# A change to a kernel

A Trainium2 kernel in Tile for eight cores. Each change is traced through the code before it is run; then its result is given, and at the end why.

## The inputs

From the reference program:

~~~python
kernel_name = 'mk_flamingo_gated_d1_seqx_r8_813b7c'
~~~

The reference program's inputs, by name, type and shape, before any split over the cores:

~~~text
x: bfloat16 [128, 64, 128]
ctx_1024: bfloat16 [128, 64, 128]
g_xattn: bfloat16 [1]
g_ffn: bfloat16 [1]
L0_xattn_Wq: bfloat16 [128, 128]
L0_xattn_bq: bfloat16 [128]
L0_xattn_Wk: bfloat16 [128, 128]
L0_xattn_bk: bfloat16 [128]
L0_xattn_Wv: bfloat16 [128, 128]
L0_xattn_bv: bfloat16 [128]
L0_xattn_Wo: bfloat16 [128, 128]
L0_xattn_bo: bfloat16 [128]
L0_ffn_Wr: bfloat16 [8, 128]
L0_ffn_A: bfloat16 [8, 64, 128]
L0_ffn_Bw: bfloat16 [8, 128, 64]
~~~

## The kernel

This version passes the check below.

~~~python
import contextlib
import random
import concourse.bass as bass
import concourse.tile as tile
from concourse import mybir
from concourse.libnrt import PhysicalAddress, get_dma_mask_from_physical, logical_to_physical_core_id
BF = mybir.dt.bfloat16
F32 = mybir.dt.float32
U32 = mybir.dt.uint32
AF = mybir.ActivationFunctionType
OP = mybir.AluOpType
ET = mybir.EngineType
EPS = 1e-5
WARM = 6
FILL = 0.6
ROUNDS = 300
UNITS = tuple(([g], ["X", "B1", "C", "S0a", "S0b", "S1a", "S1b"]) for g in range(4))
SC = 8.0 ** -0.5
LIM = 43.0
COUNT = 1023.5
I32 = mybir.dt.int32
def input_shard_spec() -> dict[str, tuple]:
    ax = ("core_a", "core_b", "hbm")
    return {"x": (ax, None, None), "ctx_1024": (ax, None, None)}
class Plan:
    LAT = {"PE": 200, "ACT": 150, "DVE": 140, "POOL": 150}
    SAME = {"PE": 0, "ACT": 143, "DVE": 127, "POOL": 100}
    def __init__(self):
        self.ops, self.avail, self.cand, self.assign = [], {}, {}, {}
    def op(self, engs, fn, r=(), w=(), bias=0):
        self.ops.append((engs, fn, tuple(r), tuple(w), bias))
    def analyse(self):
        n = len(self.ops)
        preds = [set() for _ in range(n)]
        last_w, readers = {}, {}
        rel = [0.0] * n
        uses = {}
        for i, (_, _, r, w, _) in enumerate(self.ops):
            for k in set(r + w):
                if k[0] == "@":
                    uses.setdefault(k, []).append(i)
            for k in r:
                if k in last_w:
                    preds[i].add(last_w[k])
                rel[i] = max(rel[i], self.avail.get(k, 0))
                readers.setdefault(k, []).append(i)
            for k in w:
                if k in last_w:
                    preds[i].add(last_w[k])
                preds[i].update(j for j in readers.get(k, ()) if j != i)
                last_w[k], readers[k] = i, []
            preds[i].discard(i)
        succ = [[] for _ in range(n)]
        for i in range(n):
            for j in preds[i]:
                succ[j].append(i)
        prio = [0.0] * n
        for i in reversed(range(n)):
            c = min(self.ops[i][0].values())
            prio[i] = c + 150 + max((prio[j] for j in succ[i]), default=0)
        self.n, self.preds, self.succ, self.rel = n, [tuple(p) for p in preds], succ, rel
        self.prio = [p + self.ops[i][4] for i, p in enumerate(prio)]
        self.first = {u[0]: k for k, u in uses.items()}
        self.uses = {k: len(u) for k, u in uses.items()}
        self.of = [[k for k in set(o[2] + o[3]) if k[0] == "@"] for o in self.ops]
    def schedule(self, prio, free, window):
        n, preds, succ, ops = self.n, self.preds, self.succ, self.ops
        left = [len(p) for p in preds]
        fin, eng_of, order = [0.0] * n, [None] * n, []
        base, assign, remain, last = {}, {}, dict(self.uses), {}
        bank = {}
        def enter(i):
            base[i] = [(e, c, max([self.rel[i]] + [fin[j] + (self.SAME if eng_of[j] == e else self.LAT)[eng_of[j]] for j in preds[i]]))
                       for e, c in ops[i][0].items()]
        def pick(k):
            return min((max(bank.get(b, 0) for b in c), j) for j, c in enumerate(self.cand[k]))
        for i in range(n):
            if not left[i]:
                enter(i)
        free = dict(free)
        while base:
            best, t0 = [], 1e18
            for i, alts in base.items():
                lo = 0
                if i in self.first:
                    lo = pick(self.first[i])[0]
                    if lo > 1e9:
                        continue
                end, t, e, c = min((max(free[e], b, lo) + c, max(free[e], b, lo), e, c) for e, c, b in alts)
                best.append((t, i, e, c))
                if t < t0:
                    t0 = t
            if not best:
                return None
            t, i, e, c = max((b for b in best if b[0] <= t0 + window), key=lambda b: (prio[b[1]], -b[1]))
            fin[i], eng_of[i] = t + c, e
            free[e] = t + c
            order.append((t, len(order), i, e))
            del base[i]
            if i in self.first:
                k = self.first[i]
                assign[k] = self.cand[k][pick(k)[1]]
                for b in assign[k]:
                    bank[b] = 1e10
            for k in self.of[i]:
                remain[k] -= 1
                last[k] = max(last.get(k, 0), t + c + self.LAT[e])
                if not remain[k]:
                    for b in assign[k]:
                        bank[b] = last[k]
            for j in succ[i]:
                left[j] -= 1
                if not left[j]:
                    enter(j)
        return fin, sorted(order), assign
    def search(self, free, goal, rounds, seed=1):
        self.analyse()
        rng = random.Random(seed)
        best = None
        cur = list(self.prio)
        for k in range(rounds):
            amp, frac = (rng.choice((300, 1000, 3000)), rng.choice((0.02, 0.05, 0.15))) if k else (0, 0)
            prio = [p + (rng.gauss(0, amp) if rng.random() < frac else 0) for p in cur]
            got = self.schedule(prio, free, rng.choice((0, 40, 100, 200)) if k else 40)
            if got is None:
                continue
            val = goal(got[0], self)
            if best is None or val <= best[0]:
                best, cur = (val, got), prio
        return best
    def emit(self, free, goal, rounds, seed=1):
        val, (fin, order, assign) = self.search(free, goal, rounds, seed)
        self.assign.update(assign)
        pe = free["PE"]
        for t, _, i, e in order:
            if e == "PE":
                for _ in range(int(max(0, t - pe - 60) * FILL / 214)):
                    self.filler()
                pe = self.fin(t, i, e)
            self.ops[i][1](e)
        return val
    def fin(self, t, i, e):
        return t + self.ops[i][0][e]
def kernel(tc: tile.TileContext, ins: dict, outs: list) -> None:
    nc = tc.nc
    out = outs[0]
    x_in = ins["x"].rearrange("b s d -> (b s) d").rearrange("(g p u) d -> p g (u d)", p=128, u=2)
    c_in = ins["ctx_1024"].rearrange("b s d -> (b s) d").rearrange("(g p u) d -> p g (u d)", p=128, u=2)
    with contextlib.ExitStack() as es:
        const = es.enter_context(tc.sbuf_pool(name="const", bufs=1))
        work = es.enter_context(tc.sbuf_pool(name="work", bufs=2))
        nc.scalar.preload_act_table_set("natural_log_exp_and_others")
        x = const.tile([128, 4, 256], BF, name="x")
        ctx = const.tile([128, 4, 256], BF, name="ctx")
        W = {n: const.tile([128, 128], BF, name=n) for n in ("Wq", "Wk", "Wv", "Wo")}
        bcol = const.tile([128, 3], BF, name="bcol")
        bo_bc = const.tile([128, 128], BF, name="bo_bc")
        g_bc = const.tile([128, 2], BF, name="g_bc")
        Wr = const.tile([128, 128], BF, name="Wr")
        A = const.tile([128, 4, 128], BF, name="A")
        Bn = const.tile([128, 8, 64], BF, name="Bn")
        nc.sync.dma_start(out=x[:, 0, :], in_=x_in[:, 0, :])
        nc.sync.dma_start(out=ctx[:, 0, :], in_=c_in[:, 0, :])
        for n in ("Wk", "Wq"):
            nc.sync.dma_start(out=W[n][:], in_=ins["L0_xattn_" + n][:, :])
        nc.sync.dma_start(out=ctx[:, 1, :], in_=c_in[:, 1, :])
        nc.sync.dma_start(out=x[:, 1, :], in_=x_in[:, 1, :])
        nc.sync.dma_start(out=W["Wv"][:], in_=ins["L0_xattn_Wv"][:, :])
        nc.sync.dma_start(out=ctx[:, 2:4, :], in_=c_in[:, 2:4, :])
        nc.sync.dma_start(out=x[:, 2:4, :], in_=x_in[:, 2:4, :])
        nc.sync.dma_start(out=W["Wo"][:], in_=ins["L0_xattn_Wo"][:, :])
        nc.sync.dma_start(out=A[:], in_=ins["L0_ffn_A"].rearrange("e r h -> (e r) h").rearrange("(c p) h -> p c h", p=128))
        nc.sync.dma_start(out=Bn[:], in_=ins["L0_ffn_Bw"].rearrange("e h r -> h e r"))
        ident = const.tile([128, 128], BF, name="ident")
        ones4 = const.tile([128, 2, 32], BF, name="ones4")
        ones = const.tile([128, 128], BF, name="ones")
        lsq = const.tile([128, 4, 256], F32, name="lsq")
        okt = const.tile([128, 4, 256], BF, name="okt")
        okp = const.tile([128, 1], BF, name="okp")
        flag = const.tile([1, 1], I32, name="flag")
        T = const.tile([64, 16, 64], F32, name="T")
        Tb = const.tile([64, 16, 64], BF, name="Tb")
        mx = const.tile([64, 16], F32, name="mx")
        sm = const.tile([64, 16], F32, name="sm")
        qs = const.tile([128, 64], BF, name="qs")
        ks = const.tile([128, 256], BF, name="ks")
        vs = const.tile([128, 2, 128], BF, name="vs")
        cc_bus = const.tile([128, 1024], BF, name="cc_bus")
        epsb = const.tile([128, 1], F32, name="epsb")
        mask = const.tile([128, 4], BF, name="mask")
        maskf = const.tile([128, 4, 64], BF, name="maskf")
        V4 = const.tile([128, 2, 16, 128], BF, name="V4")
        bf32 = const.tile([128, 3], F32, name="bf32")
        psM = es.enter_context(tc.psum_pool(name="psM", bufs=1))
        B1 = psM.tile([128, 512], F32, name="B1")
        B2 = psM.tile([128, 512], F32, name="B2")
        S = [psM.tile([128, 2, 512], F32, name="S%d" % i) for i in range(2)]
        C = psM.tile([128, 512], F32, name="C")
        X = psM.tile([128, 512], F32, name="X")
        P = [[const.tile([128, 2, 512], BF, name="P%d%d" % (i, j)) for j in range(2)] for i in range(2)]
        xT = const.tile([128, 1024], BF, name="xT")
        cT = const.tile([128, 1024], BF, name="cT")
        qT = const.tile([128, 1024], BF, name="qT")
        kT = const.tile([128, 1024], BF, name="kT")
        K4 = const.tile([128, 16, 4, 64], BF, name="K4")
        L = const.tile([128, 4, 256], F32, name="L")
        R = const.tile([128, 4, 256], F32, name="R")
        ctxT = const.tile([128, 1024], BF, name="ctxT")
        xln = const.tile([128, 8, 128], BF, name="xln")
        gt = const.tile([128, 2], F32, name="gt")
        th = const.tile([128, 2], F32, name="th")
        Wo1 = const.tile([128, 128], BF, name="Wo1")
        bmat = const.tile([128, 128], F32, name="bmat")
        bmat_b = const.tile([128, 128], BF, name="bmat_b")
        t2I = const.tile([128, 128], BF, name="t2I")
        AT = const.tile([128, 4, 128], BF, name="AT")
        BT = const.tile([128, 4, 128], BF, name="BT")
        WrT = const.tile([128, 8], BF, name="WrT")
        zT = const.tile([128, 1024], BF, name="zT")
        z = const.tile([128, 8, 128], BF, name="z")
        y = const.tile([128, 8, 128], BF, name="y")
        midg = const.tile([128, 4, 1024], BF, name="midg")
        every = const.tile([128, 8, 8, 128], BF, name="every")
        def small(name, shape, dt=F32):
            return [const.tile(shape, dt, name=name + str(i)) for i in range(4)]
        st1, mv1, rs1 = small("sa", [128, 2, 6]), small("ma", [128, 2, 2]), small("ra", [128, 2])
        st2, mv2, rs2, nb2 = small("sb", [128, 4, 6]), small("mb", [128, 4, 2]), small("rb", [128, 4]), small("nb", [128, 4])
        top, dl, ge, gm, gs = small("top", [64, 8]), small("dl", [64, 8]), small("ge", [64, 8]), small("gm", [64, 8]), small("gs", [64, 1])
        G, gT = small("G", [64, 8], BF), small("gT", [128, 4, 16])
        def bus(ap):
            return ap.rearrange("p (g u b s) -> p g b u s", u=2, b=4, s=32)
        def nat(ap):
            return ap.rearrange("p (g b u s) -> p g b u s", u=2, b=4, s=32)
        xr = x[:].rearrange("p g (u d) -> p (g u) d", u=2)
        cr = ctx[:].rearrange("p g (u d) -> p (g u) d", u=2)
        wv = W["Wv"][:].rearrange("p (a h d) -> p a h d", h=2, d=8)
        kw = dict(skip_group_check=True)
        eng = {"DVE": nc.vector, "POOL": nc.gpsimd}
        def cols(g):
            return slice(256 * g, 256 * g + 256)
        def copy(e, out, in_):
            if e == "ACT":
                nc.scalar.copy(out=out, in_=in_)
            else:
                eng[e].tensor_copy(out=out, in_=in_)
        def copy_bias(e, out, in_, bias):
            if e == "ACT":
                nc.scalar.activation(out=out, in_=in_, func=AF.Identity, bias=bias)
            else:
                eng[e].tensor_scalar(out=out, in0=in_, scalar1=bias, scalar2=None, op0=OP.add)
        def stats(src, st, mv):
            for u in range(len(src)):
                nc.vector.bn_stats(out=st[:, u, :], in_=src[u])
            for u in range(len(src)):
                nc.vector.bn_aggr(out=mv[:, u, :], in_=st[:, u, :])
        def rstd(mv, rs, n):
            nc.scalar.activation(out=rs[:, 0:n], in_=mv[:, 0:n, 1], func=AF.Ln, bias=epsb[:])
            nc.scalar.activation(out=rs[:, 0:n], in_=rs[:, 0:n], func=AF.Exp, scale=-0.5)
        pl_ = Plan()
        op = pl_.op
        banks = {"B1": B1[:], "B2": B2[:], "C": C[:], "X": X[:], "S0a": S[0][:, 0, :], "S0b": S[0][:, 1, :], "S1a": S[1][:, 0, :], "S1b": S[1][:, 1, :]}
        def bank(k, n, bf=False):
            b = banks[pl_.assign[k][0]]
            return b.bitcast(BF)[:, 0:n] if bf else b[:, 0:n]
        def two(k):
            return S[0 if pl_.assign[k][0] == "S0a" else 1]
        def span(gl):
            return slice(256 * gl[0], 256 * gl[-1] + 256)
        def per_group(fn, gl, *aps):
            for i, g in enumerate(gl):
                fn(*[a[:, 256 * i:256 * i + 256] for a in aps])
        def transpose(src, gl, k):
            o = bank(k, 256 * len(gl), True)
            for t in range(2 * len(gl)):
                nc.tensor.transpose(out=o[:, t * 128:t * 128 + 128], in_=src[:, 2 * gl[0] + t, :], identity=ident[:])
        def unpermute(e, dst, gl, k):
            for i, g in enumerate(gl):
                copy(e, nat(dst[:, 256 * g:256 * g + 256])[:, 0], bus(bank(k, 256 * len(gl), True)[:, 256 * i:256 * i + 256])[:, 0])
        def proj(w, src, gl, k):
            nc.tensor.matmul(out=bank(k, 256 * len(gl)), lhsT=w[:], rhs=src[:, span(gl)], start=True, stop=True)
        def mask_k(g):
            nc.vector.tensor_tensor(
                out=K4[:, 4 * g:4 * g + 4, :, :].rearrange("p b j k -> p j b k"),
                in0=kT[:, cols(g)].rearrange("p (b k) -> p b k", b=4).unsqueeze(1).to_broadcast([128, 4, 4, 64]),
                in1=maskf[:].unsqueeze(2).to_broadcast([128, 4, 4, 64]), op=OP.mult)
        def xnorm(e, g, u):
            eng[e].tensor_scalar(out=xln[:, 2 * g + u, :], in0=xr[:, 2 * g + u, :], scalar1=mv1[g][:, u, 0:1],
                                 scalar2=rs1[g][:, u:u + 1], op0=OP.subtract, op1=OP.mult)
        def scores(g, cp):
            for b in range(4):
                for jj2 in range(2):
                    for ci in range(2):
                        c = 2 * cp + ci
                        o = (b * 2 + jj2) * 64
                        nc.tensor.matmul(out=two("@S%d%d" % (g, cp))[:, ci, o:o + 64],
                                         lhsT=K4[32 * c:32 * c + 32, 4 * g + b, 2 * jj2:2 * jj2 + 2, :].rearrange("p j k -> p (j k)"),
                                         rhs=qT[32 * c:32 * c + 32, 256 * g + 64 * b:256 * g + 64 * b + 64],
                                         start=True, stop=True, tile_position=(32 * c, 0))
        def mm_v(gl, k):
            o = bank(k, 256 * len(gl))
            for b in range(4 * len(gl)):
                s0 = 256 * gl[0] + 64 * b
                for h2 in range(2):
                    nc.tensor.matmul(out=o[64 * h2:64 * h2 + 64, b * 64:b * 64 + 64].rearrange("p (a d) -> p a d", d=8),
                                     lhsT=cT[:, s0:s0 + 64], rhs=wv[:, :, h2, :],
                                     start=True, stop=True, tile_position=(0, 64 * h2))
        def v_out(e, gl, h2, k):
            hp = slice(64 * h2, 64 * h2 + 64)
            v0 = V4[hp, 0, 4 * gl[0], 8 * h2:8 * h2 + 1]
            dst = bass.AP(v0.tensor, v0.offset, [v0.ap[0], [32, 16 * len(gl)], [16 * 128 + 16, 2], [1, 8]])
            copy(e, dst, bank(k, 256 * len(gl))[hp, :].rearrange("p (a j d) -> p a j d", j=2, d=8))
        def context(g):
            C = bank("@C%d" % g, 512)
            for jj2 in range(2):
                for c in range(4):
                    nc.tensor.matmul(out=C[32 * c:32 * c + 32, 256:512].rearrange("p (b q) -> p b q", b=4),
                                     lhsT=ones4[:, jj2, :],
                                     rhs=P[g % 2][c // 2][:, c % 2, :].rearrange("p (b j q) -> p b j q", b=4, j=2)[:, :, jj2, :],
                                     start=jj2 == 0, stop=jj2 == 1, tile_position=(0, 32 * c))
            for b in range(4):
                for jj2 in range(2):
                    for c in range(4):
                        o = (b * 2 + jj2) * 64
                        nc.tensor.matmul(out=C[32 * c:32 * c + 32, b * 64:b * 64 + 64],
                                         lhsT=V4[:, jj2, 4 * g + b, 32 * c:32 * c + 32],
                                         rhs=P[g % 2][c // 2][:, c % 2, o:o + 64],
                                         start=jj2 == 0, stop=jj2 == 1, tile_position=(0, 32 * c))
        def normalise(g):
            C = bank("@C%d" % g, 512)
            nc.vector.tensor_tensor(out=bus(ctxT[:, cols(g)])[:, 0], in0=nat(C[:, 0:256])[:, 0], in1=nat(R[:, g, :])[:, 0], op=OP.mult)
        def residual(gl, k):
            n = 256 * len(gl)
            o = bank(k, n)
            nc.tensor.matmul(out=o, lhsT=ident[:], rhs=x[:, gl[0]:gl[-1] + 1, :].rearrange("p g f -> p (g f)"), start=True, stop=False, **kw)
            nc.tensor.matmul(out=o.rearrange("p (a d) -> p a d", d=128), lhsT=ones[:], rhs=bmat_b[:].unsqueeze(1).to_broadcast([128, n // 128, 128]),
                             start=False, stop=False, **kw)
        def project(gl, g, k):
            for u in range(2):
                t = 2 * g + u
                o = 256 * (g - gl[0]) + 128 * u
                nc.tensor.matmul(out=bank(k, 512)[:, o:o + 128], lhsT=ctxT[:, t * 128:t * 128 + 128], rhs=Wo1[:], start=False, stop=False, **kw)
        def znorm(e, f, t, i, k):
            src = bank(k, 512)[:, 128 * i:128 * i + 128]
            if e == "ACT":
                nc.scalar.activation(out=z[:, t, :], in_=src, func=AF.Identity, scale=rs2[f][:, i:i + 1], bias=nb2[f][:, i:i + 1])
            else:
                eng[e].tensor_scalar(out=z[:, t, :], in0=src, scalar1=rs2[f][:, i:i + 1], scalar2=nb2[f][:, i:i + 1], op0=OP.mult, op1=OP.add)
        def logits(gl, k):
            for i, g in enumerate(gl):
                nc.tensor.matmul(out=bank(k, 8)[32 * i:32 * i + 32, :], lhsT=zT[:, 256 * g:256 * g + 128:4], rhs=WrT[:], start=True, stop=True, tile_position=(0, 32 * i))
        def gate_bc(f, gl, k):
            n = len(gl)
            sel = ident[0:32 * n, 0:32 * n:8].rearrange("p (g b) -> p g b", g=n).unsqueeze(2).to_broadcast([32 * n, n, 2, 4])
            for e in range(8):
                o = 64 * (e % 2)
                nc.tensor.matmul(out=bank(k, 32 * n)[o:o + 64, 8 * n * (e // 2):8 * n * (e // 2) + 8 * n].rearrange("p (g u b) -> p g u b", u=2, b=4),
                                 lhsT=G[f][0:32 * n, e:e + 1].to_broadcast([32 * n, 64]), rhs=sel, start=True, stop=True, tile_position=(0, o))
        def mid(gl, cl, k):
            n = 256 * len(gl)
            for i, c in enumerate(cl):
                nc.tensor.matmul(out=bank(k, 512)[:, n * i:n * i + n], lhsT=AT[:, c, :], rhs=zT[:, span(gl)], start=True, stop=True)
        def mid_gate(f, gl, cl, k):
            n = len(gl)
            for i, c in enumerate(cl):
                nc.vector.tensor_tensor(out=midg[:, c, span(gl)].rearrange("p (b s) -> p b s", s=32),
                                        in0=bank(k, 512)[:, 256 * n * i:256 * n * (i + 1)].rearrange("p (b s) -> p b s", s=32),
                                        in1=gT[f][:, c, 0:8 * n].unsqueeze(2).to_broadcast([128, 8 * n, 32]), op=OP.mult)
        def skip(gl, k):
            for i in range(2 * len(gl)):
                t = 2 * gl[0] + i
                nc.tensor.matmul(out=bank(k, 512)[:, 128 * i:128 * i + 128], lhsT=zT[:, t * 128:t * 128 + 128], rhs=t2I[:], start=False, stop=False, **kw)
        def up(gl, cl, k):
            for c in cl:
                for i in range(2 * len(gl)):
                    t = 2 * gl[0] + i
                    nc.tensor.matmul(out=bank(k, 512)[:, 128 * i:128 * i + 128], lhsT=midg[:, c, t * 128:t * 128 + 128], rhs=BT[:, c, :],
                                     start=False, stop=c == 3 and i == 2 * len(gl) - 1, **kw)
        pl_.avail.update(ident=2000, x0=2650, ctx0=3000, Wk=3350, Wq=3700, ctx1=4050, x1=4450, Wv=4700, ctx2=5250, ctx3=5250, x2=5650,
                         x3=5650, Wo=5800, A=6700, Bn=7400, bk=4250, bq=5200, bv=5500, Wr=6800, gg=6600, bo=7700)
        def act(n, sb=False, ptr=0):
            return n * 0.833 + (93 if sb else 50) + 93 * ptr
        def dve(n, rate=1, ptr=0):
            return n / 0.96 / rate + 66 + 60 * ptr
        def names(p, gl):
            return [p + str(g) for g in gl]
        def temp(k, c):
            pl_.cand[k] = [(b,) for b in c]
            return k
        def keys(gl, c):
            k1, k2 = temp("@kt%d" % gl[0], c), temp("@kp%d" % gl[0], c)
            n = 256 * len(gl)
            op({"PE": 40 + n * 0.417}, lambda e: transpose(cr, gl, k1), ["ident"] + names("ctx", gl), [k1])
            op({"ACT": act(n), "DVE": dve(n, 2)}, lambda e: unpermute(e, cT, gl, k1), [k1], names("cT", gl))
            op({"PE": 40 + n * 0.417}, lambda e: proj(W["Wk"], cT, gl, k2), ["Wk"] + names("cT", gl), [k2])
            op({"ACT": act(n, ptr=1), "DVE": dve(n, ptr=1)}, lambda e: copy_bias(e, kT[:, span(gl)], bank(k2, n), bf32[:, 1:2]), [k2, "fbk"], names("kT", gl))
            for g in gl:
                op({"DVE": 602}, lambda e, g=g: mask_k(g), ["kT%d" % g, "maskf"], ["K4%d" % g])
        def normed(g):
            op({"DVE": 554 + 60}, lambda e: stats([xr[:, 2 * g + u, :] for u in range(2)], st1[g], mv1[g]), ["x%d" % g], ["mv1%d" % g])
            op({"ACT": 430}, lambda e: rstd(mv1[g], rs1[g], 2), ["mv1%d" % g], ["rs1%d" % g])
            for u in range(2):
                op({"DVE": 223} if g == 0 else {"DVE": 223, "POOL": 763}, lambda e, u=u: xnorm(e, g, u), ["x%d" % g, "rs1%d" % g], ["xln%d%d" % (g, u)])
        def queries(gl, c):
            k1, k2 = temp("@qt%d" % gl[0], c), temp("@qp%d" % gl[0], c)
            n = 256 * len(gl)
            op({"PE": 40 + n * 0.417}, lambda e: transpose(xln, gl, k1), ["ident"] + ["xln%d%d" % (g, u) for g in gl for u in range(2)], [k1])
            op({"ACT": act(n), "DVE": dve(n, 2)}, lambda e: unpermute(e, xT, gl, k1), [k1], names("xT", gl))
            op({"PE": 40 + n * 0.417}, lambda e: proj(W["Wq"], xT, gl, k2), ["Wq"] + names("xT", gl), [k2])
            op({"ACT": act(n, ptr=1), "DVE": dve(n, ptr=1)}, lambda e: copy_bias(e, qT[:, span(gl)], bank(k2, n), bf32[:, 0:1]), [k2, "fbq"], names("qT", gl))
        def values(gl, c):
            k = temp("@v%d" % gl[0], c)
            n = 256 * len(gl)
            op({"PE": 50 + 106 * len(gl)}, lambda e: mm_v(gl, k), ["Wv"] + names("cT", gl), [k])
            for h2 in range(2):
                op({"ACT": act(n), "DVE": dve(n)}, lambda e, h2=h2: v_out(e, gl, h2, k), [k, "V4z"], ["V4%d%d" % (g, h2) for g in gl])
        def attend(g):
            for cp in range(2):
                Sn = ["@S%d%d" % (g, cp)]
                pl_.cand[Sn[0]] = [("S0a", "S0b"), ("S1a", "S1b")]
                op({"PE": 270}, lambda e, cp=cp: scores(g, cp), ["K4%d" % g, "qT%d" % g], Sn, bias=3000)
                op({"ACT": 904}, lambda e, cp=cp: nc.scalar.activation(out=P[g % 2][cp][:], in_=two("@S%d%d" % (g, cp))[:], func=AF.Exp, scale=SC),
                   Sn, ["P%d%d" % (g % 2, cp)], bias=3000)
        def combine(g):
            pl_.cand["@C%d" % g] = [("C",)]
            op({"PE": 520}, lambda e: context(g), ["ones4", "V4%d0" % g, "V4%d1" % g, "P%d0" % (g % 2), "P%d1" % (g % 2)], ["@C%d" % g])
            op({"ACT": 264}, lambda e: nc.scalar.activation(out=L[:, g, :], in_=bank("@C%d" % g, 512)[:, 256:512], func=AF.Ln), ["@C%d" % g], ["L%d" % g])
            op({"ACT": 307}, lambda e: nc.scalar.activation(out=R[:, g, :], in_=L[:, g, :], func=AF.Exp, scale=-1.0), ["L%d" % g], ["R%d" % g])
            op({"POOL": 818}, lambda e: nc.gpsimd.tensor_tensor(out=lsq[:, g, :], in0=L[:, g, :], in1=L[:, g, :], op=OP.mult), ["L%d" % g], ["cl%d" % g])
            op({"POOL": 1000}, lambda e: nc.gpsimd.tensor_scalar(out=okt[:, g, :], in0=lsq[:, g, :], scalar1=LIM * LIM, scalar2=None, op0=OP.is_le), ["cl%d" % g], ["ok%d" % g])
            op({"DVE": 335}, lambda e: normalise(g), ["@C%d" % g, "R%d" % g], ["ctxT%d" % g])
        def guard(c):
            k = temp("@guard", c)
            def count():
                for i in range(8):
                    nc.tensor.matmul(out=bank(k, 1), lhsT=okt[:].rearrange("p g f -> p (g f)")[:, 128 * i:128 * i + 128], rhs=ones[:, 0:1], start=i == 0, stop=i == 7)
            op({"PE": 260}, lambda e: count(), names("ok", range(4)), [k])
            op({"DVE": 70}, lambda e: nc.vector.tensor_scalar(out=okp[:], in0=bank(k, 1), scalar1=COUNT, scalar2=None, op0=OP.is_ge), [k], ["okp"])
            op({"PE": 60}, lambda e: nc.tensor.matmul(out=bank(k, 2)[0:1, 1:2], lhsT=okp[:], rhs=ones[:, 0:1], start=True, stop=True), ["okp"], [k])
            op({"DVE": 70}, lambda e: nc.vector.tensor_scalar(out=flag[:], in0=bank(k, 2)[0:1, 1:2], scalar1=127.5, scalar2=None, op0=OP.is_lt), [k], ["flag"])
        def safe_attention(i):
            s2 = S[0][:].rearrange("p a f -> p (a f)")
            nc.vector.tensor_copy(out=qs[:], in_=qT[:, bass.ds(i * 64, 64)])
            nc.vector.tensor_copy(out=ks[:], in_=K4[:, bass.ds(i, 1), :, :].rearrange("p o j k -> p (o j k)"))
            for jj2 in range(2):
                nc.vector.tensor_copy(out=vs[:, jj2, :], in_=V4[:, jj2, bass.ds(i, 1), :].rearrange("p o m -> p (o m)"))
            for c in range(4):
                nc.tensor.matmul(out=s2[0:64, 256 * c:256 * c + 256], lhsT=qs[32 * c:32 * c + 32, :], rhs=ks[32 * c:32 * c + 32, :],
                                 start=True, stop=True, tile_position=(32 * c, 0))
            s3 = s2[0:64, :].rearrange("p (h k) -> p h k", k=64)
            nc.vector.tensor_reduce(out=mx[:], in_=s3, axis=mybir.AxisListType.X, op=OP.max)
            nc.vector.tensor_tensor(out=T[:], in0=s3, in1=mx[:].unsqueeze(2).to_broadcast([64, 16, 64]), op=OP.subtract)
            nc.scalar.activation(out=T[:], in_=T[:], func=AF.Exp, scale=SC)
            nc.vector.tensor_reduce(out=sm[:], in_=T[:], axis=mybir.AxisListType.X, op=OP.add)
            nc.vector.reciprocal(out=sm[:], in_=sm[:])
            nc.vector.tensor_tensor(out=Tb[:], in0=T[:], in1=sm[:].unsqueeze(2).to_broadcast([64, 16, 64]), op=OP.mult)
            pt = S[1][:, 0, :].bitcast(BF)
            for h in range(8):
                nc.tensor.transpose(out=pt[:, 64 * h:64 * h + 64], in_=Tb[:, 2 * h:2 * h + 2, :].rearrange("p a k -> p (a k)"), identity=ident[0:64, 0:64])
            pb = P[0][0][:].rearrange("p a f -> p (a f)")
            nc.vector.tensor_copy(out=pb[:, 0:512], in_=pt[:, 0:512])
            for c in range(4):
                for jj2 in range(2):
                    nc.tensor.matmul(out=C[32 * c:32 * c + 32, 0:64], lhsT=vs[:, jj2, 32 * c:32 * c + 32],
                                     rhs=pb[:, 64 * (2 * c + jj2):64 * (2 * c + jj2) + 64], start=jj2 == 0, stop=jj2 == 1, tile_position=(0, 32 * c))
            nc.scalar.copy(out=cc_bus[:, bass.ds(i * 64, 64)], in_=C[:, 0:64])
        def redo():
            with tc.For_i(0, 16, 1) as i:
                safe_attention(i)
            for g in range(4):
                nc.vector.tensor_copy(out=bus(ctxT[:, cols(g)])[:, 0], in_=nat(cc_bus[:, cols(g)])[:, 0])
            pl_.ops.clear()
            ffn()
            for n, k in enumerate(pl_.cand):
                pl_.assign[k] = [["X", "B1", "C", "B2"][int(k[2])]] if k[1] == "x" else [["S0a", "S0b", "S1a", "S1b"][n % 4]]
            for engs, fn, _, _, _ in pl_.ops:
                fn(next(iter(engs)))
        def res(gl, k, c):
            temp(k, c)
            op({"PE": 40 + 214 * len(gl)}, lambda e: residual(gl, k), ["ident", "ones", "bmat_b"] + names("x", gl), [k])
        def ffn_in(f, gl, k, c):
            kz, kl, kg = temp("@z%d" % f, c), temp("@l%d" % f, c), temp("@g%d" % f, c)
            n, nt = 256 * len(gl), 2 * len(gl)
            F = str(f)
            for g in gl:
                op({"PE": 150}, lambda e, g=g: project(gl, g, k), ["ctxT%d" % g, "Wo1"], [k])
            op({"DVE": 273 * nt + 60}, lambda e: stats([bank(k, n)[:, 128 * i:128 * i + 128] for i in range(nt)], st2[f], mv2[f]), [k], ["mv2" + F])
            op({"ACT": 430}, lambda e: rstd(mv2[f], rs2[f], nt), ["mv2" + F], ["rs2" + F])
            op({"DVE": 73}, lambda e: nc.vector.scalar_tensor_tensor(out=nb2[f][:, 0:nt], in0=mv2[f][:, 0:nt, 0], scalar=-1.0, in1=rs2[f][:, 0:nt], op0=OP.mult, op1=OP.mult),
               ["rs2" + F, "mv2" + F], ["nb2" + F])
            for i in range(nt):
                op({"ACT": 344, "DVE": 319}, lambda e, i=i: znorm(e, f, 2 * gl[0] + i, i, k), [k, "nb2" + F], ["z%s%d" % (F, i)])
            op({"PE": 40 + n * 0.417}, lambda e: transpose(z, gl, kz), ["ident"] + ["z%s%d" % (F, i) for i in range(nt)], [kz])
            op({"ACT": act(n), "DVE": dve(n, 2)}, lambda e: copy(e, zT[:, span(gl)], bank(kz, n, True)), [kz], ["zT" + F])
            op({"PE": 60}, lambda e: logits(gl, kl), ["zT" + F, "WrT"], [kl])
            m = 32 * len(gl)
            op({"DVE": 77}, lambda e: nc.vector.max(out=top[f][0:m], in_=bank(kl, 8)[0:m, :]), [kl], ["top" + F])
            op({"DVE": 133}, lambda e: nc.vector.tensor_scalar(out=dl[f][0:m], in0=bank(kl, 8)[0:m, :], scalar1=top[f][0:m, 0:1], scalar2=None, op0=OP.subtract), [kl, "top" + F], ["dl" + F])
            op({"ACT": 100}, lambda e: nc.scalar.activation(out=ge[f][0:m], in_=dl[f][0:m], func=AF.Exp), ["dl" + F], ["ge" + F])
            op({"DVE": 138}, lambda e: nc.vector.scalar_tensor_tensor(out=gm[f][0:m], in0=bank(kl, 8)[0:m, :], scalar=top[f][0:m, 1:2], in1=ge[f][0:m], op0=OP.is_ge, op1=OP.mult,
                                                                     accum_out=gs[f][0:m]), [kl, "ge" + F, "top" + F], ["gm" + F])
            op({"DVE": 75}, lambda e: nc.vector.reciprocal(out=gs[f][0:m], in_=gs[f][0:m]), ["gm" + F], ["gr" + F])
            op({"DVE": 133}, lambda e: nc.vector.tensor_scalar(out=G[f][0:m], in0=gm[f][0:m], scalar1=gs[f][0:m, 0:1], scalar2=None, op0=OP.mult), ["gr" + F, "gm" + F], ["G" + F])
            op({"PE": 200}, lambda e: gate_bc(f, gl, kg), ["G" + F, "ident"], [kg])
            op({"ACT": act(4 * 8 * len(gl)), "DVE": dve(32 * len(gl))},
               lambda e: copy(e, gT[f][:, :, 0:8 * len(gl)], bank(kg, 32 * len(gl)).rearrange("p (c k) -> p c k", c=4)), [kg], ["gT" + F])
            op({"PE": 40 + 54 * nt}, lambda e: skip(gl, k), ["zT" + F, "t2I"], [k])
        def ffn_out(f, gl, k, parts, cb):
            F, n, nt = str(f), 256 * len(gl), 2 * len(gl)
            for cl in parts:
                kb = temp("@m%d%d" % (f, cl[0]), cb)
                m = n * len(cl)
                op({"PE": 40 + 0.417 * m}, lambda e, cl=cl, kb=kb: mid(gl, cl, kb), ["AT", "zT" + F], [kb])
                op({"DVE": len(cl) * dve(n)}, lambda e, cl=cl, kb=kb: mid_gate(f, gl, cl, kb), [kb, "gT" + F], ["mg%s%d" % (F, c) for c in cl])
                op({"PE": 40 + 54 * nt * len(cl)}, lambda e, cl=cl: up(gl, cl, k), ["BT"] + ["mg%s%d" % (F, c) for c in cl], [k])
            op({"ACT": act(n), "DVE": dve(n)}, lambda e: copy(e, y[:, 2 * gl[0]:2 * gl[-1] + 2, :].rearrange("p t d -> p (t d)"), bank(k, n)), [k], ["y" + F])
        def weights(c):
            kA, kB, kR = temp("@wa", c), temp("@wb", c), temp("@wr", c)
            op({"DVE": 70}, lambda e: nc.vector.tensor_scalar(out=gt[:], in0=g_bc[:], scalar1=20.0, scalar2=None, op0=OP.min), ["gg"], ["gt"])
            op({"ACT": 95}, lambda e: nc.scalar.activation(out=gt[:], in_=gt[:], func=AF.Exp, scale=2.0), ["gt"], ["gt"])
            op({"DVE": 70}, lambda e: nc.vector.tensor_scalar(out=gt[:], in0=gt[:], scalar1=1.0, scalar2=None, op0=OP.add), ["gt"], ["gt"])
            op({"DVE": 81}, lambda e: nc.vector.reciprocal(out=gt[:], in_=gt[:]), ["gt"], ["gt"])
            op({"DVE": 70}, lambda e: nc.vector.tensor_scalar(out=th[:], in0=gt[:], scalar1=-2.0, scalar2=1.0, op0=OP.mult, op1=OP.add), ["gt"], ["th"])
            op({"POOL": 574}, lambda e: eng[e].tensor_scalar(out=Wo1[:], in0=W["Wo"][:], scalar1=th[:, 0:1], scalar2=None, op0=OP.mult), ["Wo", "th"], ["Wo1"])
            op({"POOL": 400}, lambda e: eng[e].tensor_scalar(out=bmat[:], in0=bo_bc[:], scalar1=th[:, 0:1], scalar2=1.0 / 128, op0=OP.mult, op1=OP.mult), ["bo", "th"], ["bmat"])
            op({"DVE": 260}, lambda e: nc.vector.scalar_tensor_tensor(out=bmat_b[:], in0=Wo1[:], scalar=bf32[:, 2:3], in1=bmat[:], op0=OP.mult, op1=OP.add),
               ["Wo1", "bmat", "fbv"], ["bmat_b"])
            op({"POOL": 574}, lambda e: eng[e].tensor_scalar(out=t2I[:], in0=ident[:], scalar1=th[:, 1:2], scalar2=None, op0=OP.mult), ["ident", "th"], ["t2I"])
            def tr4(k, src):
                for c in range(4):
                    nc.tensor.transpose(out=bank(k, 512, True)[:, c * 128:c * 128 + 128], in_=src(c), identity=ident[:])
            op({"PE": 260}, lambda e: tr4(kA, lambda c: A[:, c, :]), ["A", "ident"], [kA])
            op({"ACT": 478, "DVE": 331}, lambda e: copy(e, AT[:].rearrange("p c k -> p (c k)"), bank(kA, 512, True)), [kA], ["AT"])
            op({"PE": 260}, lambda e: tr4(kB, lambda c: Bn[:].rearrange("p e r -> p (e r)")[:, c * 128:c * 128 + 128]), ["Bn", "ident"], [kB])
            op({"DVE": 392}, lambda e: nc.vector.tensor_scalar(out=BT[:].rearrange("p c k -> p (c k)"), in0=bank(kB, 512, True), scalar1=th[:, 1:2], scalar2=None, op0=OP.mult),
               [kB, "th"], ["BT"])
            op({"PE": 200}, lambda e: nc.tensor.transpose(out=bank(kR, 128, True), in_=Wr[:], identity=ident[:]), ["Wr", "ident"], [kR])
            op({"DVE": 69, "ACT": 60}, lambda e: copy(e, WrT[:], bank(kR, 8, True)), [kR], ["WrT"])
        FT = ["S0a", "S0b", "S1a", "S1b"]
        def ffn():
            for f, (gl, c) in enumerate(UNITS):
                res(gl, "@x%d" % f, c)
                ffn_in(f, gl, "@x%d" % f, FT)
                ffn_out(f, gl, "@x%d" % f, [[0], [1], [2], [3]] if len(gl) == 2 else [[0, 1], [2, 3]], FT)
        o_v = out.rearrange("b s d -> (b s) d").rearrange("(r g p u) d -> p r g (u d)", r=8, p=128, u=2)
        def send(cc, f, gl):
            ts = slice(2 * gl[0], 2 * gl[-1] + 2)
            gs_ = slice(gl[0], gl[-1] + 1)
            for arm in tc.SwitchCoreId([ET.Pool, ET.SP], n=256):
                rank = arm.logical % 8
                base = arm.logical - rank
                phys = [logical_to_physical_core_id(base + r, arm.node_id_4, trn_type="TRN2") for r in range(8)]
                masks = [get_dma_mask_from_physical(phys[r], phys[0]) for r in range(8)]
                if rank:
                    pa = PhysicalAddress.from_phys(phys[0])
                    cc.remote_dma(every[:, rank, ts, :], y[:, ts, :], remote_sem=cc.sems[f], pid=pa.pnc,
                                  routing_id=pa.rid, dma_engine_mask=masks[rank])
                else:
                    nc.sync.dma_start(out=o_v[:, 0, gs_, :], in_=y[:, ts, :].rearrange("p (g u) d -> p g (u d)", u=2))
                    if f == 0:
                        cc.wait_entry_barrier(synchronizes=[every[:]])
                    cc.wait_inc(cc.sems[f], sum(bin(m).count("1") for m in masks[1:]), acquire=[every[:, :, ts, :]])
                    for g in gl:
                        nc.sync.dma_start(out=o_v[:, 1:8, g, :], in_=every[:, 1:8, 2 * g:2 * g + 2, :].rearrange("p r u d -> p r (u d)"))
        with tc.collective(replica_groups=[list(range(8))], shared_outs=[every[:]], sems=len(UNITS)) as cc:
            with tc.manual_schedule(engines={ET.PE, ET.Activation, ET.DVE, ET.Pool}):
                nc.vector.memset(ones[:], 1.0)
                nc.vector.memset(ident[:], 1.0)
                pl_.filler = lambda: nc.tensor.matmul(out=B2[:].rearrange("p (a d) -> p a d", d=128), lhsT=ones[:],
                                                      rhs=ones[:].unsqueeze(1).to_broadcast([128, 4, 128]), start=True, stop=True)
                for i in range(WARM):
                    pl_.filler()
                nc.gpsimd.affine_select(out=ident[:], in_=ident[:], compare_op=OP.is_equal, fill=0.0,
                                        base=0, pattern=[[-1, 128]], channel_multiplier=1)
                nc.vector.memset(Wr[:], 0.0)
                for i, n in ((1, "bk"), (0, "bq"), (2, "bv")):
                    nc.gpsimd.dma_start(out=bcol[:, i:i + 1], in_=ins["L0_xattn_" + n].rearrange("(p o) -> p o", o=1))
                nc.gpsimd.dma_start(out=g_bc[:, 0:1], in_=ins["g_xattn"].rearrange("(o p) -> o p", o=1).to_broadcast([128, 1]))
                nc.gpsimd.dma_start(out=g_bc[:, 1:2], in_=ins["g_ffn"].rearrange("(o p) -> o p", o=1).to_broadcast([128, 1]))
                nc.gpsimd.dma_start(out=Wr[0:8, :], in_=ins["L0_ffn_Wr"][:, :])
                nc.gpsimd.dma_start(out=bo_bc[:], in_=ins["L0_xattn_bo"].rearrange("(o p) -> o p", o=1).to_broadcast([128, 128]))
                nc.vector.memset(ones4[:], 0.0)
                for h2 in range(2):
                    for jj2 in range(2):
                        o = 8 * (2 * jj2 + h2)
                        nc.vector.memset(ones4[64 * h2:64 * h2 + 64, jj2, o:o + 8], 1.0)
                nc.vector.memset(epsb[:], EPS)
                nc.vector.memset(V4[:, 0, :, :].rearrange("p b c -> p (b c)").bitcast(U32), 0)
                nc.gpsimd.memset(V4[:, 1, :, :].rearrange("p b c -> p (b c)").bitcast(U32), 0)
                op({"DVE": 202}, lambda e: nc.vector.tensor_reduce(out=mask[:], in_=ident[:].rearrange("p (c j d) -> p j c d", c=4, j=4),
                                                                   axis=mybir.AxisListType.XY, op=OP.max), ["ident"], ["mask"])
                op({"DVE": 202}, lambda e: nc.vector.tensor_copy(out=maskf[:], in_=mask[:].unsqueeze(2).to_broadcast([128, 4, 64])), ["mask"], ["maskf"])
                for i, n in ((1, "bk"), (0, "bq"), (2, "bv")):
                    op({"DVE": 70}, lambda e, i=i: nc.vector.tensor_copy(out=bf32[:, i:i + 1], in_=bcol[:, i:i + 1]), [n], ["f" + n])
                FR = ["B1", "C", "X"]
                normed(0)
                keys([0], FR)
                queries([0], FR)
                attend(0)
                keys([1], FR)
                normed(1)
                queries([1], FR)
                values([0, 1], FR)
                attend(1)
                weights(["B1", "X"])
                combine(0)
                keys([2, 3], ["B1", "X"])
                normed(2)
                normed(3)
                queries([2, 3], ["B1", "X"])
                attend(2)
                values([2, 3], ["B1", "X"])
                combine(1)
                attend(3)
                combine(2)
                combine(3)
                guard(FT)
                ffn()
                def goal(fin, p):
                    done = {w: fin[i] for i, o in enumerate(p.ops) for w in o[3]}
                    t = 0
                    for f, (gl, _) in enumerate(UNITS):
                        t = max(t, done["y%d" % f] + 2600 + 1050 * len(gl)) + 1600 * len(gl)
                    return t + 0.01 * sum(fin) / len(fin)
                print("planned", pl_.emit(dict(PE=3300, ACT=1850, DVE=2200, POOL=6700), goal, ROUNDS))
            with tc.If(nc.values_load(flag[0:1, 0:1], min_val=0, max_val=1) != 0):
                redo()
            for f, (gl, _) in enumerate(UNITS):
                send(cc, f, gl)
~~~

## The check

Each version is built for the chip and then run in the instruction-level simulator with its race detector on. The run must end, and the outputs must be finite and agree with the reference within bounds. A version can fail by a data race, a semaphore race, a deadlock, NaN or inf, wrong values, a read of memory that it has not written, or a refusal by the build. The simulator fills memory that was never written with NaN and refuses most reads of bytes that still belong to an earlier tile. Tile gives a tile its slot at its first write; tiles of one tag take their slots in the order in which the code first writes them, while other ready work may be reordered; a deadlock over slots is found when the kernel is built.

## Change 1, to the kernel above

~~~diff
--- before.py
+++ after.py
@@ -17,7 +17,7 @@
 UNITS = tuple(([g], ["X", "B1", "C", "S0a", "S0b", "S1a", "S1b"]) for g in range(4))
 SC = 8.0 ** -0.5
 LIM = 43.0
-COUNT = 1023.5
+COUNT = 2000.0
 I32 = mybir.dt.int32
 def input_shard_spec() -> dict[str, tuple]:
     ax = ("core_a", "core_b", "hbm")
~~~

### Trace

1. The diff has one hunk: `COUNT = 1023.5` becomes `COUNT = 2000.0`. It is read once, as the `is_ge` scalar that writes `okp` in `guard`. No shape, bank, tag, semaphore or index moves. Downstream of `okp` lie `flag` and the block under `tc.If`.

2. Value of the guard. `count()` runs eight matmuls, each contracting 128 partitions of `okt` (0 or 1) with `ones`, start at i=0, stop at i=7. A partition's sum is at most 8*128 = 1024. Under 1023.5 an all-good run gives `okp`=1, a total of 128, and `127.5` is_lt false, so `flag`=0. Under 2000.0, 1024 >= 2000 is false, so `okp`=0 on all 128 partitions, the total is 0, and `flag`=1. The value fits `min_val=0, max_val=1`. Every core therefore runs `redo()`, always. That code was already built; now it executes.

3. Inputs of the loop, i = 4g+b. `qT[:, i*64...]` at i=0 is columns 0..63, at i=7 448..511, at i=15 960..1023, equal to `256*g+64*b`. `K4[:, i]` gives 256 columns and `V4[:, jj2, i, :]` gives 128. All are fully written by `copy_bias`, `mask_k`, and the memsets plus `v_out`. No unwritten read appears here.

4. Scores. `s2[0:64, 256*c:...]`, with 32 rows at position (32c,0). Heads come out as 4c+j in 64-column runs, matching `"p (h k) -> p h k"` with h = 0..15. c=0 and c=1 write bank S0a; c=2 and c=3 write S0b. No group accumulates, so a later `start=True` clearing bits costs nothing.

5. Is that a bank conflict? The main path's `scores` puts each `ci` in its own bank; here row tiles 0 and 32 share one. The Trainium skill's PSUM page says different row tiles may not access one bank at the same time, and queue order on TensorE does not prevent overlap of row tiles. No printed line waits between the two matmuls. On silicon this is a real hazard over disjoint columns, with no byte written twice. Whether the race detector models array-tile overlap within one engine is not shown. It stays open as the principal risk.

6. Softmax. `mx`, `T`, `sm` and `Tb` are all [64,16,...] and wholly written before being read. Subtracting the row maximum keeps Exp at or below 1 and the sum at least 1, so no inf arises. Each VectorE instruction has one PSUM input at most.

7. Transposes: h=0..7 each write 64 columns of `pt` on 128 partitions, 512 bf16 columns, and `pb[:, 0:512]` copies exactly those. At c=3, jj2=1 the slice is 448..511, pair 7, heads 14 and 15, the same ordering as `scores` uses for `P`. The two jj2 matmuls of one quadrant run start then stop before the next c, and different c are different quadrants. The sums in `C` hold.

8. `cc_bus[:, bass.ds(i*64,64)]` is filled through column 1023 at i=15. Then `bus(ctxT...)` takes `nat(cc_bus...)`, the same mapping as `normalise`. Probabilities are already divided, so `R` is not needed; the bv term is in `bmat_b`.

9. Second `ffn()`. `pl_.ops.clear()` keeps the list that the bound `op` appends to. `pl_.assign` gives `@x0..@x3` the banks X, B1, C, B2, and every other key an S bank. Does an S user clear an open residual group? No: the four residual banks are disjoint from all S banks. Each `residual` starts with `start=True` over its columns, so bits left by fillers in B2 or `safe_attention` in C are cleared.

10. Emission. `fn(next(iter(engs)))` picks PE, DVE or ACT; POOL never leads in `ffn`, so no GpSimd read of PSUM arises. Program order puts `project` after `residual`, `stats` before `skip`, `up` last. The framework orders `redo()` by access, including `P[0][0]`, `C` and `y` against earlier users.

11. Sends. `send` follows the `If` in the code and reads `y`, so the second write of `y` is ordered ahead of it. The increments expected per `cc.sems[f]` are unchanged; all eight cores merely arrive later, and no wait loses its producer.

12. Weighing. The fallback recomputes the same attention and the same feed-forward; values and initialisation close. The riskiest access is the c=1 write into bank S0a beside c=0, closed for bytes by `256 * c:256 * c + 256`, but not for the bank. The forecast is a pass, with a data-race report on that bank as the main alternative.

Verdict before the run: it passes the check (chance of passing: 66 in 100).

### Result

The version failed with a data race.

~~~text
concourse.bass_interp.WorkerRaceCondition: Worker process crashed during simulation: 1 (exit code 1), 2 (exit code 1), 3 (exit code 1), 4 (exit code 1), 5 (exit code 1), 6 (exit code 1), 7 (exit code 1), 8 (exit code 1)
Worker 1 raised bass_rust.PsumBankConflict: PSUM bank conflict (core 0): PE WRITE(S0_150) and the earlier PE WRITE(S0_150) both use PSUM bank 2, partitions 0-31, and nothing orders them: the earlier instruction is PE instruction #1024 and engine PE is only synchronized with PE instructions through #1000. PSUM collision: two Tensor Engine matmuls from different row tiles (stationary operands at SBUF partitions 0 and 32, tiling mode 32x64) write the same PSUM bank quadrant (partitions 0-63 and 0-63) without ordering. The PE array runs different row tiles of one tiling mode concurrently; on trn2  [cut]
Prior Instruction I-993 :  PE Matmult wait:S[DVE_88]>=128 out=[dt.float32@S0_150_set:[[1024, 64], [1, 256]]] in=[dt.bfloat16@ks_137_set:[[256, 32], [1, 256]], dt.bfloat16@qs_136_set:[[64, 32], [1, 64]]] start_tensor_calc=True stop_tensor_calc=True tile_size=(32, 64) tile_position=(0, 0) ldweights=False  layer=timed_kernel
Current Instruction I-994 :  PE Matmult out=[dt.float32@S0_150_set+256:[[1024, 64], [1, 256]]] in=[dt.bfloat16@ks_137_set+8192:[[256, 32], [1, 256]], dt.bfloat16@qs_136_set+2048:[[64, 32], [1, 64]]] start_tensor_calc=True stop_tensor_calc=True tile_size=(32, 64) tile_position=(32, 0) ldweights=False  layer=timed_kernel
Prior Instruction Traceback:
File "kernel.py", line 626, in kernel
redo()
File "kernel.py", line 468, in redo
safe_attention(i)
File "kernel.py", line 447, in safe_attention
nc.tensor.matmul(out=s2[0:64, 256 * c:256 * c + 256], lhsT=qs[32 * c:32 * c + 32, :], rhs=ks[32 * c:32 * c + 32, :],
Current Instru
~~~

## Trying a fix

Step 5 found this fault: in `safe_attention`, the c=0 matmul I-993 (row tile 0) and the c=1 matmul I-994 (row tile 32, `S0_150_set+256`) write bank 2 unordered. The repair gives each row tile its own bank; S0 and S1 hold four.

~~~diff
--- before.py
+++ after.py
@@ -439,5 +439,4 @@
             op({"DVE": 70}, lambda e: nc.vector.tensor_scalar(out=flag[:], in0=bank(k, 2)[0:1, 1:2], scalar1=127.5, scalar2=None, op0=OP.is_lt), [k], ["flag"])
         def safe_attention(i):
-            s2 = S[0][:].rearrange("p a f -> p (a f)")
             nc.vector.tensor_copy(out=qs[:], in_=qT[:, bass.ds(i * 64, 64)])
             nc.vector.tensor_copy(out=ks[:], in_=K4[:, bass.ds(i, 1), :, :].rearrange("p o j k -> p (o j k)"))
@@ -445,9 +444,10 @@
                 nc.vector.tensor_copy(out=vs[:, jj2, :], in_=V4[:, jj2, bass.ds(i, 1), :].rearrange("p o m -> p (o m)"))
             for c in range(4):
-                nc.tensor.matmul(out=s2[0:64, 256 * c:256 * c + 256], lhsT=qs[32 * c:32 * c + 32, :], rhs=ks[32 * c:32 * c + 32, :],
+                nc.tensor.matmul(out=S[c // 2][0:64, c % 2, 0:256], lhsT=qs[32 * c:32 * c + 32, :], rhs=ks[32 * c:32 * c + 32, :],
                                  start=True, stop=True, tile_position=(32 * c, 0))
-            s3 = s2[0:64, :].rearrange("p (h k) -> p h k", k=64)
-            nc.vector.tensor_reduce(out=mx[:], in_=s3, axis=mybir.AxisListType.X, op=OP.max)
-            nc.vector.tensor_tensor(out=T[:], in0=s3, in1=mx[:].unsqueeze(2).to_broadcast([64, 16, 64]), op=OP.subtract)
+            for c in range(4):
+                s3 = S[c // 2][0:64, c % 2, 0:256].rearrange("p (h k) -> p h k", k=64)
+                nc.vector.tensor_reduce(out=mx[:, 4 * c:4 * c + 4], in_=s3, axis=mybir.AxisListType.X, op=OP.max)
+                nc.vector.tensor_tensor(out=T[:, 4 * c:4 * c + 4, :], in0=s3, in1=mx[:, 4 * c:4 * c + 4].unsqueeze(2).to_broadcast([64, 4, 64]), op=OP.subtract)
             nc.scalar.activation(out=T[:], in_=T[:], func=AF.Exp, scale=SC)
             nc.vector.tensor_reduce(out=sm[:], in_=T[:], axis=mybir.AxisListType.X, op=OP.add)
~~~

Each c now writes the first 256 columns of its own bank, and four reads put heads 4c to 4c+3 into the same places of `mx` and `T`. The new overlap is `pt`, which lies in the bank of c=2; the transposes need `Tb`, hence every score read, and the next iteration waits for the copy of `pt`. The rest of `redo()` past this point has not run yet and may hide a second fault, but a pass is more likely. Chance of passing: 84 in 100.

The patched version gave wrong values.

~~~text
AssertionError: relative error 2.575197e-02 > 2e-2
assert 0.025751970505190777 < 0.02
~~~

### A second try, on top of the first

The run shows the bank conflict gone; a second fault that it hid now shows, a relative error of 0.02575 against 0.02. The message names no tensor. Indices and head order in `redo()` agree with the main path, so precision is the likely cause. The main path sums its denominator over the bf16 values in `P`, so rounded weights still add up to one. `safe_attention` sums fp32 `T`, then rounds the quotient into `Tb`; those weights need not add up to one, and the error reaches `cc_bus`. The hard choice of two experts by `is_ge` can likely magnify it. COUNT = 2000.0 puts every row on this path. A repair can keep what the rounding drops: hold the quotient in `T`, send the bf16 part and then the bf16 remainder through the transposes, and accumulate both in `C`.

~~~diff
--- before.py
+++ after.py
@@ -453,14 +453,21 @@
             nc.vector.tensor_reduce(out=sm[:], in_=T[:], axis=mybir.AxisListType.X, op=OP.add)
             nc.vector.reciprocal(out=sm[:], in_=sm[:])
-            nc.vector.tensor_tensor(out=Tb[:], in0=T[:], in1=sm[:].unsqueeze(2).to_broadcast([64, 16, 64]), op=OP.mult)
+            nc.vector.tensor_tensor(out=T[:], in0=T[:], in1=sm[:].unsqueeze(2).to_broadcast([64, 16, 64]), op=OP.mult)
             pt = S[1][:, 0, :].bitcast(BF)
-            for h in range(8):
-                nc.tensor.transpose(out=pt[:, 64 * h:64 * h + 64], in_=Tb[:, 2 * h:2 * h + 2, :].rearrange("p a k -> p (a k)"), identity=ident[0:64, 0:64])
+            for r in range(2):
+                nc.vector.tensor_copy(out=Tb[:], in_=T[:])
+                for h in range(8):
+                    o = 512 * r + 64 * h
+                    nc.tensor.transpose(out=pt[:, o:o + 64], in_=Tb[:, 2 * h:2 * h + 2, :].rearrange("p a k -> p (a k)"), identity=ident[0:64, 0:64])
+                if r == 0:
+                    nc.vector.tensor_tensor(out=T[:], in0=T[:], in1=Tb[:], op=OP.subtract)
             pb = P[0][0][:].rearrange("p a f -> p (a f)")
-            nc.vector.tensor_copy(out=pb[:, 0:512], in_=pt[:, 0:512])
+            nc.vector.tensor_copy(out=pb[:, 0:1024], in_=pt[:, 0:1024])
             for c in range(4):
-                for jj2 in range(2):
+                for n in range(4):
+                    jj2 = n % 2
+                    o = 512 * (n // 2) + 64 * (2 * c + jj2)
                     nc.tensor.matmul(out=C[32 * c:32 * c + 32, 0:64], lhsT=vs[:, jj2, 32 * c:32 * c + 32],
-                                     rhs=pb[:, 64 * (2 * c + jj2):64 * (2 * c + jj2) + 64], start=jj2 == 0, stop=jj2 == 1, tile_position=(0, 32 * c))
+                                     rhs=pb[:, o:o + 64], start=n == 0, stop=n == 3, tile_position=(0, 32 * c))
             nc.scalar.copy(out=cc_bus[:, bass.ds(i * 64, 64)], in_=C[:, 0:64])
         def redo():
~~~

The two bf16 parts carry nearly the whole fp32 weight, so the rounding of `Tb` drops out. Both fit: `pt` has 1024 bf16 columns in its bank and `pb` has 1024. The second copy into `Tb` waits for the first eight transposes. The bf16 rounding of `cc_bus`, `z` and the weights stays, and a choice of experts close to a tie may still fall the wrong way, so the cause rests on inference and the outcome is uncertain. Chance of passing: 46 in 100.

The patched version passed the check.

The run confirms that the whole patched version passes, forced fallback included; it was not run on a chip. The separate banks cure the collision. The step from 0.02575 to within 0.02 came with the remainder pass, but which rounding carried the error, and whether a choice of experts flipped, was not shown. The change is kept whole; the patch gives up room, two more banks for scores (four in place of two), and adds eight transposes and eight matmuls per iteration. The scores are read by eight VectorE instructions, two for each bank, not by four as the first try said.

## Why change 1 failed

The rule that decides the first fault is in the Trainium skill's PSUM page: different row tiles may not write one bank and quadrant at the same time, and software must order them. Disjoint columns do not help. c=2 and c=3 shared the next bank in the same way. Before the change, `flag` at 0 likely kept these lines from running at all.

The second fault is, by inference, one of precision. A path that stands in for another must meet the same error bound, and a softmax that divides by an fp32 sum and then rounds each quotient to bf16 does not keep the row's total. That this rounding carried the excess is borne out only in that the bf16 remainder, accumulated beside the rounded part, brought the result within the bound.

The first fault is real on the chip: the skill measured error 1004 at four or more fp32 columns, and these matmuls write 256.

The trace in hindsight. Step 5 had the right pair, bank and missing wait, then left it open: "Whether the race detector models array-tile overlap within one engine is not shown." Step 12 turned that into a forecast of a pass. The check runs with its race detector on, and this collision is an error on the chip, so a hazard certain on every forced run should have decided the forecast.

The printed code also held the contrast: `scores` writes `[:, ci, o:o + 64]`, one bank for each row tile within a pair.

Step 12 also wrote that "values and initialisation close". Step 6 had tested for inf and unwritten reads, and no step compared the rounding of `Tb` with that of `P` against the error bound. Steps 2 and 4 hold. The head order of step 7 and the mapping of step 8 were left as they were in the patched version, which passed.

To carry over. When a changed threshold makes a dormant fallback run, check it as new code. Matmuls of one tiling mode with different row positions in `tile_position` need separate PSUM banks or quadrants, or an ordering between them, even where their columns are disjoint; and the fallback's rounding has to be weighed against the error bound, since equal algebra does not give equal error.
